# Reworked prologue and loop scheduling: scale and zero-point broadcast, row sums split into halves over two PSUM banks, and waits for the next pair of tiles moved ahead

A Trainium2 kernel in raw Bass, reviewed for correctness before it was run.

## The reference

~~~python
import numpy as np
import jax
import jax.numpy as jnp
def _softmax(x, axis=-1):
    return jax.nn.softmax(x, axis=axis)
def _gelu(x):
    return jax.nn.gelu(x, approximate=True)
def _silu(x):
    return jax.nn.silu(x)
def _sigmoid(x):
    return jax.nn.sigmoid(x)
def _layernorm(x, axis=-1, eps=1e-05):
    m = jnp.mean(x, axis=axis, keepdims=True)
    v = jnp.var(x, axis=axis, keepdims=True)
    return (x - m) / jnp.sqrt(v + eps)
def _scatter_add(tgt, idx, src, axis=0):
    return tgt.at[idx].add(src)
def _segment_sum(src, seg, n):
    return jax.ops.segment_sum(src, seg, n)
kernel_name = 'mk_adaln_ffn_d1_seqx_r4_6cd185'
def setup_inputs(seed: int=0):
    np.random.seed(seed)
    _w = jnp.asarray
    def _rec_inputs():
        import jax
        import jax.numpy as jnp
        _rk = jax.random.key(seed)
        x = -7.109e-05 + 0.9999 * jax.random.normal(jax.random.fold_in(_rk, 1), (64, 64, 1024), jnp.float32)
        _lenS = 64 - jax.random.randint(jax.random.fold_in(_rk, 7), (64,), 0, max(1, 64 // 4) + 1, jnp.int32)
        _lenS2 = 64 - jax.random.randint(jax.random.fold_in(_rk, 8), (64,), 0, max(1, 64 // 4) + 1, jnp.int32)
        itok_B_0_15 = jax.random.randint(jax.random.fold_in(_rk, 11), (64,), 0, 16, jnp.int32)
        return (x, itok_B_0_15)
    x, itok_B_0_15 = _rec_inputs()
    def _L0_cond_setup():
        import jax, jax.numpy as jnp
        import numpy as np
        NUM_CONDITIONS = 16
        IN_CH = 64
        OUT_CH = 64
        B = 64
        T = 1024
        key = jax.random.key(seed)
        k_x, k_w, k_c = jax.random.split(key, 3)
        x = jax.random.normal(k_x, (B, IN_CH, T), dtype=jnp.float32)
        bound = float(np.sqrt(6.0 / IN_CH))
        weights = jax.random.uniform(k_w, (NUM_CONDITIONS, IN_CH, OUT_CH), dtype=jnp.float32, minval=-bound, maxval=bound)
        condition = jax.random.randint(k_c, (B,), 0, NUM_CONDITIONS, dtype=jnp.int64)
        return {'x': x, 'weights': weights, 'condition': condition}
    _L0_cond_all = _L0_cond_setup()
    _L0_cond_in = {k: v for k, v in _L0_cond_all.items() if k in ('weights',)}
    del _L0_cond_all
    def _L0_ffn_setup():
        import jax, jax.numpy as jnp
        import numpy as np
        IN_FEATURES = 1024
        def _dequantize(qweight, scale, zero_point):
            N, K_packed = qweight.shape
            groups = K_packed // 3
            p = qweight.reshape(N, groups, 3)
            v0 = p[:, :, 0] & 63
            v1 = p[:, :, 0] >> 6 & 63
            v2 = p[:, :, 1] & 63
            v3 = p[:, :, 2] & 63
            unpacked = jnp.stack([v0, v1, v2, v3], axis=2).reshape(N, groups * 4)
            unpacked = unpacked[:, :IN_FEATURES]
            return (unpacked.astype(jnp.float32) - zero_point) * scale
        key = jax.random.key(seed)
        k1, k2, k3, k4, k5 = jax.random.split(key, 5)
        x = jax.random.normal(k1, (8, 512, 1024), dtype=jnp.float32)
        qweight = jax.random.randint(k2, (1024, 768), 0, 1024, dtype=jnp.int32)
        weight_scale = jax.random.uniform(k3, (1024, 1), dtype=jnp.float32) * 0.02 + 0.001
        weight_zero_point = jax.random.uniform(k4, (1024, 1), dtype=jnp.float32) * 63.0
        bias = jax.random.normal(k5, (1024,), dtype=jnp.float32)
        return {'x': x, 'qweight': qweight, 'weight_scale': weight_scale, 'weight_zero_point': weight_zero_point, 'bias': bias}
    _L0_ffn_all = _L0_ffn_setup()
    _L0_ffn_in = {k: v for k, v in _L0_ffn_all.items() if k in ('qweight', 'weight_scale', 'weight_zero_point', 'bias')}
    del _L0_ffn_all
    return {'x': x, 'itok_B_0_15': itok_B_0_15, 'L0_cond_weights': _L0_cond_in['weights'], 'L0_ffn_qweight': _L0_ffn_in['qweight'], 'L0_ffn_weight_scale': _L0_ffn_in['weight_scale'], 'L0_ffn_weight_zero_point': _L0_ffn_in['weight_zero_point'], 'L0_ffn_bias': _L0_ffn_in['bias']}
def reference(x, itok_B_0_15, L0_cond_weights, L0_ffn_qweight, L0_ffn_weight_scale, L0_ffn_weight_zero_point, L0_ffn_bias):
    import jax
    import jax.numpy as jnp
    def _L0_cond_ref(x, weights, condition):
        import jax, jax.numpy as jnp
        import numpy as np
        NUM_CONDITIONS = 16
        IN_CH = 64
        OUT_CH = 64
        B = 64
        T = 1024
        W = weights[condition]
        return jnp.einsum('bct,bcd->bdt', x, W)
    def _L0_ffn_ref(x, qweight, weight_scale, weight_zero_point, bias):
        import jax, jax.numpy as jnp
        import numpy as np
        IN_FEATURES = 1024
        def _dequantize(qweight, scale, zero_point):
            N, K_packed = qweight.shape
            groups = K_packed // 3
            p = qweight.reshape(N, groups, 3)
            v0 = p[:, :, 0] & 63
            v1 = p[:, :, 0] >> 6 & 63
            v2 = p[:, :, 1] & 63
            v3 = p[:, :, 2] & 63
            unpacked = jnp.stack([v0, v1, v2, v3], axis=2).reshape(N, groups * 4)
            unpacked = unpacked[:, :IN_FEATURES]
            return (unpacked.astype(jnp.float32) - zero_point) * scale
        w = _dequantize(qweight, weight_scale, weight_zero_point)
        return jnp.einsum('bsk,nk->bsn', x, w) + bias
    x = x + _L0_ffn_ref(_L0_cond_ref(x, L0_cond_weights, itok_B_0_15), L0_ffn_qweight, L0_ffn_weight_scale, L0_ffn_weight_zero_point, L0_ffn_bias)
    return x
_drawn_inputs = setup_inputs
def setup_inputs(seed=0):
    import zlib
    import numpy as np
    out = dict(_drawn_inputs(seed))
    spreads = {}
    factors = {}
    for name, (base, spread) in spreads.items():
        noise = np.random.default_rng([zlib.crc32(name.encode()), seed]).standard_normal(out[name].shape)
        drawn = base * np.exp(spread * noise) if base else spread * noise
        out[name] = jnp.asarray(drawn.astype(out[name].dtype))
    for name, factor in factors.items():
        out[name] = (out[name] * factor).astype(out[name].dtype)
    return out
~~~

## The kernel before

This version passed the check below.

~~~python
from contextlib import ExitStack
import concourse.bass as bass
from concourse import mybir
ALU = mybir.AluOpType
ACT = mybir.ActivationFunctionType
F32 = mybir.dt.float32
F32R = mybir.dt.float32r
BF16 = mybir.dt.bfloat16
I32 = mybir.dt.int32
I16 = mybir.dt.int16
P = 128
WARMUP = 5
QCENTER = 32.0
QMASK = 63
QBITS = 6
def adaln_ffn(nc: bass.Bass, x, cond, weights, qweight, scale, zero, bias, out):
    B, C, K = x.shape
    NCOND, _, S = weights.shape
    N, KP = qweight.shape
    assert C == S == P // 2 and N == K
    G = KP // 3
    KT = K // P
    NT = N // P
    H = 2
    NH = N // H
    TILES = B // 2
    RING = 4
    LEAD = 2
    PAIRS = [(j, j + 1) for j in range(0, RING, 2)]
    LOADLEAD = LEAD + RING
    TRIPS = TILES // RING
    assert TILES % RING == 0
    x_rows = x.rearrange("b c k -> (b c) k")
    out_rows = out.rearrange("b s n -> (b s) n")
    with ExitStack() as ctx:
        def sb(name, shape, dt):
            return ctx.enter_context(nc.sbuf_tensor(name, shape, dt))
        def psum(name, shape, dt):
            return ctx.enter_context(nc.psum_tensor(name, shape, dt))
        def sem(name):
            return ctx.enter_context(nc.semaphore(name))
        ids = sb("ids", [1, B], I32)
        x_sb = sb("x_sb", [P, RING, K], F32)
        w_sb = sb("w_sb", [P, RING, P], F32)
        y_hi = sb("y_hi", [P, RING, KT, P], F32R)
        y_lo = sb("y_lo", [P, RING, KT, P], F32R)
        qT = sb("qT", [P, KT, N], F32R)
        q_raw = sb("q_raw", [P, NT, KP], I32)
        q_int = sb("q_int", [P, 4, G, 4], I16)
        ident = sb("ident", [P, P], BF16)
        scale_row = sb("scale_row", [1, N], F32)
        zero_row = sb("zero_row", [1, N], F32)
        ones = sb("ones", [1, P], F32)
        scale_bc = sb("scale_bc", [P, N], F32)
        bias_bc = sb("bias_bc", [P, N], F32)
        zs_bc = sb("zs_bc", [P, N], F32)
        xsum = sb("xsum", [P, RING], F32)
        ysum = sb("ysum", [P, RING], F32)
        warm = sb("warm", [P, 512], BF16)
        junk = sb("junk", [P, 2, K], BF16)
        resid = sb("resid", [P, RING, N], F32)
        o_sb = sb("o_sb", [P, 2, N], F32)
        y_ps = psum("y_ps", [P, 2, 2, KT, S], F32)
        o_ps = psum("o_ps", [P, H, NH], F32)
        ysum_ps = psum("ysum_ps", [P, 512], F32)
        qt_ps = psum("qt_ps", [P, KT, P], BF16)
        qt_banks = [qt_ps[:, :, :], o_ps[:, 1, :].bitcast(BF16).rearrange("p (t n) -> p t n", t=KT)]
        scale_ps = [y_ps[:, 1, 0, :, :].rearrange("p t r -> p (t r)"), o_ps[:, 0, :]]
        zero_ps = [y_ps[:, 1, h, :, :].rearrange("p t r -> p (t r)") for h in range(H)]
        last_pieces = [(o_ps[:, 1, 0:NH // 2], NH, NH // 2),
                       (y_ps[:, 0, 0, :, :].rearrange("p t r -> p (t r)")[:, 0:NH // 2], NH + NH // 2, NH // 2)]
        ids_loaded = sem("ids_loaded")
        x_loaded = [sem(f"x_loaded{s}") for s in range(RING)]
        w_loaded = [sem(f"w_loaded{s}") for s in range(RING)]
        q_loaded = [sem(f"q_loaded{n}") for n in range(NT)]
        scale_loaded = sem("scale_loaded")
        zero_loaded = sem("zero_loaded")
        bias_loaded = sem("bias_loaded")
        w_zeroed = sem("w_zeroed")
        blank_ready = sem("blank_ready")
        ident_ready = sem("ident_ready")
        ones_ready = sem("ones_ready")
        row_ps_ready = sem("row_ps_ready")
        scale_ready = sem("scale_ready")
        zs_ready = sem("zs_ready")
        q_part = sem("q_part")
        qt_ps_ready = sem("qt_ps_ready")
        qt_ready = sem("qt_ready")
        warm_ready = sem("warm_ready")
        y_ps_ready = sem("y_ps_ready")
        y_hi_ready = sem("y_hi_ready")
        y_lo_ready = sem("y_lo_ready")
        xsum_ready = sem("xsum_ready")
        ysum_ps_ready = sem("ysum_ps_ready")
        ysum_ready = sem("ysum_ready")
        xbias_ready = sem("xbias_ready")
        resid_ready = sem("resid_ready")
        o_ps_ready = [sem(f"o_ps_ready{h}") for h in range(H)]
        scaled = [sem(f"scaled{h}") for h in range(H)]
        o_ready = [sem(f"o_ready{h}") for h in range(H)]
        o_stored = [[sem(f"o_stored{h}_{s}") for s in range(2)] for h in range(H)]
        block = ctx.enter_context(nc.Block())
        def x_arrived(eng, j, i):
            eng.wait_ge(x_loaded[j % RING], (i + j // RING + 1) * 16)
        def load_q(eng, n):
            eng.dma_start(q_raw[:, n, :], qweight[n * P:(n + 1) * P, :]).then_inc(q_loaded[n], 16)
        def load_row(eng, row, src, s):
            eng.dma_start(row[:], src.rearrange("n a -> a n")).then_inc(s, 16)
        @block.sync
        def _(sp):
            def load_x(j, i):
                t = i * RING + j
                sp.dma_start(x_sb[:, j % RING, :],
                             x_rows[bass.ds(t * P, P), :]).then_inc(x_loaded[j % RING], 16)
            def load_w(j, i):
                t = i * RING + j
                picked = [sp.value_load(ids[0:1, bass.ds(t * 2 + half, 1)], min_val=0, max_val=NCOND - 1)
                          for half in range(2)]
                for half in range(2):
                    rows = slice(half * S, (half + 1) * S)
                    sp.dma_start(w_sb[rows, j % RING, rows],
                                 weights[bass.ds(picked[half], 1), :, :].rearrange("a c s -> (a c) s")
                                 ).then_inc(w_loaded[j % RING], 16)
            def reload(j, i):
                old = i * RING + j - RING + 1
                sp.wait_ge(y_ps_ready, old * 2)
                sp.wait_ge(ysum_ps_ready, old)
                sp.wait_ge(xsum_ready, old)
                sp.wait_ge(xbias_ready, old)
                load_x(j, i)
                load_w(j, i)
            def store(j, i, h):
                t = i * RING + j
                sp.wait_ge(o_ready[h], t + 1)
                sp.dma_start(out_rows[bass.ds(t * P, P), h * NH:(h + 1) * NH],
                             o_sb[:, j % 2, h * NH:(h + 1) * NH]).then_inc(o_stored[h][j % 2], 16)
            def store_last():
                t = TILES - 1
                store(t % RING, t // RING, 0)
                for n, (_, col, width) in enumerate(last_pieces):
                    sp.wait_ge(o_ready[1], t + 1 + n)
                    sp.dma_start(out_rows[t * P:(t + 1) * P, col:col + width],
                                 o_sb[:, t % 2, col:col + width]).then_inc(o_stored[1][t % 2], 16)
            sp.dma_start(ids[:], cond.rearrange("(a b) -> a b", a=1)).then_inc(ids_loaded, 16)
            load_q(sp, 0)
            load_x(0, 0)
            sp.wait_ge(ids_loaded, 16)
            sp.wait_ge(w_zeroed, 1)
            load_w(0, 0)
            load_q(sp, 3)
            load_x(1, 0)
            load_w(1, 0)
            for n in range(4, NT):
                load_q(sp, n)
            sp.dma_start(bias_bc[:], bias.partition_broadcast(P)).then_inc(bias_loaded, 16)
            load_x(2, 0)
            load_w(2, 0)
            load_x(3, 0)
            load_w(3, 0)
            reload(4, 0)
            store(0, 0, 0)
            reload(5, 0)
            store(1, 0, 0)
            store(0, 0, 1)
            reload(6, 0)
            store(2, 0, 0)
            reload(7, 0)
            store(1, 0, 1)
            reload(8, 0)
            store(2, 0, 1)
            reload(9, 0)
            def step(pair, i, loads=True):
                if loads:
                    for j in pair:
                        reload(j + LOADLEAD, i)
                for j in pair:
                    for h in range(H):
                        store(j, i, h)
            for h in range(H):
                store(3, 0, h)
            with sp.Fori(1, TRIPS - 2) as i:
                for pair in PAIRS:
                    step(pair, i)
            step(PAIRS[0], TRIPS - 2)
            step(PAIRS[1], TRIPS - 2, loads=False)
            step(PAIRS[0], TRIPS - 1, loads=False)
            for h in range(H):
                store(2, TRIPS - 1, h)
            store_last()
            for h in range(H):
                for s in range(2):
                    stores = TILES // 2 + (len(last_pieces) - 1) * (h == 1 and s == (TILES - 1) % 2)
                    sp.wait_ge(o_stored[h][s], 16 * stores)
        @block.tensor
        def _(pe):
            def wait_mix(j, i):
                t = i * RING + j
                x_arrived(pe, j, i)
                pe.wait_ge(w_loaded[j % RING], (i + j // RING + 1) * 32)
                if not isinstance(t, int) or t >= 2:
                    pe.wait_ge(y_lo_ready, (t - 1) * 2)
            def mix(j, i):
                slot = j % RING
                Q = P // 2
                for kt in range(KT):
                    for part in range(2):
                        for half in range(2):
                            rows = slice(half * C, (half + 1) * C)
                            k0 = kt * P + part * Q
                            last = nc.tensor.matmul(y_ps[part * Q:(part + 1) * Q, j % 2, half, kt, :],
                                                    x_sb[rows, slot, k0:k0 + Q], w_sb[rows, slot, rows],
                                                    start=True, stop=True)
                            if kt == KT - 1 and part == 1:
                                last.then_inc(y_ps_ready, 1)
            def sum_y(j, i, paired=0):
                t = i * RING + j
                slot = j % RING
                pe.wait_ge(w_loaded[slot], (i + j // RING + 1) * 32)
                pe.wait_ge(xsum_ready, t + 1)
                if not isinstance(t, int) or t >= 1:
                    pe.wait_ge(ysum_ready, t - paired)
                nc.tensor.matmul(ysum_ps[:, slot:slot + 1], w_sb[:, slot, :], xsum[:, slot:slot + 1],
                                 start=True, stop=True).then_inc(ysum_ps_ready, 1)
            q_cols = q_int[:, :, :, :].rearrange("p n g j -> p n (g j)").bitcast(BF16)
            def transpose_q(n):
                pe.wait_ge(q_part, 3 * (n + 1))
                if n >= 2:
                    pe.wait_ge(qt_ready, n - 1)
                for kt in range(KT):
                    last = nc.tensor.transpose(qt_banks[n % 2][:, kt, :], q_cols[:, n % 4, kt * P:(kt + 1) * P],
                                               ident[:])
                last.then_inc(qt_ps_ready, 1)
            def wait_linear(j, i, h):
                t = i * RING + j
                if h == 0:
                    pe.wait_ge(y_lo_ready, t * 2 + 2)
                if not isinstance(t, int) or t >= 1:
                    pe.wait_ge(scaled[h], t)
            def linear(j, i, h):
                wait_linear(j, i, h)
                products(o_ps[:, h, :], h * NH, NH, j % RING).then_inc(o_ps_ready[h], 1)
            def products(bank, col, width, slot, kts=range(KT), parts=(y_hi, y_lo)):
                for kt in kts:
                    for part in parts:
                        last = nc.tensor.matmul(bank, part[:, slot, kt, :], qT[:, kt, col:col + width],
                                                start=(kt == 0 and part is y_hi),
                                                stop=(kt == KT - 1 and part is y_lo))
                return last
            def step(pair, i, mixes=True):
                if mixes:
                    for j in pair:
                        wait_mix(j + LEAD, i)
                    for paired, j in enumerate(pair):
                        sum_y(j + LEAD, i, paired)
                    for j in pair:
                        mix(j + LEAD, i)
                for j in pair:
                    for h in range(H):
                        linear(j, i, h)
            def keep_warm(times):
                for _ in range(times):
                    nc.tensor.matmul(ysum_ps[:], warm[:, 0:P], warm[:], start=True, stop=True)
            def spread(bank, row, h):
                nc.tensor.matmul(bank, ones[:], row[:, h * NH:(h + 1) * NH],
                                 start=True, stop=True).then_inc(row_ps_ready, 1)
            pe.wait_ge(warm_ready, 1)
            keep_warm(WARMUP)
            pe.wait_ge(ones_ready, 1)
            pe.wait_ge(scale_loaded, 16)
            spread(scale_ps[0], scale_row, 0)
            pe.wait_ge(ident_ready, 1)
            transpose_q(0)
            spread(scale_ps[1], scale_row, 1)
            transpose_q(1)
            wait_mix(0, 0)
            mix(0, 0)
            transpose_q(2)
            pe.wait_ge(zero_loaded, 16)
            pe.wait_ge(scale_ready, 1)
            for h in range(H):
                spread(zero_ps[h], zero_row, h)
            transpose_q(3)
            pe.wait_ge(scale_ready, 2)
            pe.wait_ge(qt_ready, 2)
            pe.wait_ge(y_hi_ready, 2)
            products(o_ps[:, 0, 0:2 * P], 0, 2 * P, 0, parts=(y_hi,))
            wait_linear(0, 0, 0)
            products(o_ps[:, 0, 0:2 * P], 0, 2 * P, 0, parts=(y_lo,))
            pe.wait_ge(zs_ready, 2)
            wait_mix(1, 0)
            mix(1, 0)
            transpose_q(4)
            pe.wait_ge(qt_ready, 4)
            products(o_ps[:, 0, 2 * P:NH], 2 * P, NH - 2 * P, 0).then_inc(o_ps_ready[0], 1)
            transpose_q(5)
            sum_y(0, 0)
            transpose_q(6)
            wait_linear(1, 0, 0)
            products(o_ps[:, 0, :], 0, NH, 1, range(KT // 2))
            transpose_q(7)
            products(o_ps[:, 0, :], 0, NH, 1, range(KT // 2, KT)).then_inc(o_ps_ready[0], 1)
            sum_y(1, 0)
            wait_mix(2, 0)
            mix(2, 0)
            pe.wait_ge(qt_ready, NT)
            linear(0, 0, 1)
            sum_y(2, 0)
            linear(2, 0, 0)
            wait_mix(3, 0)
            mix(3, 0)
            sum_y(3, 0)
            linear(1, 0, 1)
            wait_mix(4, 0)
            mix(4, 0)
            sum_y(4, 0)
            linear(2, 0, 1)
            wait_mix(5, 0)
            mix(5, 0)
            sum_y(5, 0)
            for h in range(H):
                linear(3, 0, h)
            with pe.Fori(1, TRIPS - 1) as i:
                for pair in PAIRS:
                    step(pair, i)
            step(PAIRS[0], TRIPS - 1)
            for h in range(H):
                linear(RING - 2, TRIPS - 1, h)
            linear(RING - 1, TRIPS - 1, 0)
            pe.wait_ge(scaled[1], TILES - 1)
            for bank, col, width in last_pieces:
                products(bank, col, width, RING - 1).then_inc(o_ps_ready[1], 1)
        @block.scalar
        def _(act):
            def sum_x(j, i):
                x_arrived(act, j, i)
                if not isinstance(i, int) or i * RING + j >= RING:
                    act.wait_ge(ysum_ps_ready, i * RING + j - RING + 1)
                nc.scalar.activation(junk[:, j % 2, :], x_sb[:, j % RING, :], ACT.Copy,
                                     accum_out=xsum[:, j % RING:j % RING + 1]).then_inc(xsum_ready, 1)
            def high(j, i):
                t = i * RING + j
                for half in range(2):
                    act.wait_ge(y_ps_ready, t * 2 + half + 1)
                    cols = slice(half * S, (half + 1) * S)
                    nc.scalar.activation(y_hi[:, j % RING, :, cols], y_ps[:, j % 2, half, :, :],
                                         ACT.Copy).then_inc(y_hi_ready, 1)
            def copy_ysum(j, i):
                t = i * RING + j
                act.wait_ge(ysum_ps_ready, t + 1)
                if not isinstance(t, int) or t >= RING:
                    act.wait_ge(resid_ready, t - RING + 1)
                slot = j % RING
                nc.scalar.activation(ysum[:, slot:slot + 1], ysum_ps[:, slot:slot + 1],
                                     ACT.Copy, scale=-1.0).then_inc(ysum_ready, 1)
            def place_q(n):
                act.wait_ge(qt_ps_ready, n + 1)
                nc.scalar.activation(qT[:, :, n * P:(n + 1) * P], qt_banks[n % 2].bitcast(I16), ACT.Copy,
                                     bias=-QCENTER).then_inc(qt_ready, 1)
            def place_scale(h):
                act.wait_ge(row_ps_ready, h + 1)
                nc.scalar.activation(scale_bc[:, h * NH:(h + 1) * NH], scale_ps[h], ACT.Copy).then_inc(scale_ready, 1)
            load_row(act, scale_row, scale, scale_loaded)
            load_row(act, zero_row, zero, zero_loaded)
            load_q(act, 1)
            load_q(act, 2)
            place_scale(0)
            place_q(0)
            place_scale(1)
            place_q(1)
            high(0, 0)
            place_q(2)
            place_q(3)
            sum_x(0, 0)
            high(1, 0)
            place_q(4)
            sum_x(1, 0)
            place_q(5)
            copy_ysum(0, 0)
            place_q(6)
            sum_x(2, 0)
            place_q(7)
            copy_ysum(1, 0)
            high(2, 0)
            copy_ysum(2, 0)
            sum_x(3, 0)
            high(3, 0)
            copy_ysum(3, 0)
            sum_x(4, 0)
            def step(pair, i, sums=True):
                for j in pair:
                    high(j + LEAD, i)
                for j in pair:
                    copy_ysum(j + LEAD, i)
                if sums:
                    for j in pair:
                        sum_x(j + 2 * LEAD, i)
            high(4, 0)
            copy_ysum(4, 0)
            sum_x(5, 0)
            high(5, 0)
            copy_ysum(5, 0)
            for t in range(6, 8):
                sum_x(t, 0)
            with act.Fori(1, TRIPS - 1) as i:
                for pair in PAIRS:
                    step(pair, i)
            step(PAIRS[0], TRIPS - 1, sums=False)
        @block.vector
        def _(dve):
            def unpack_q(n):
                dve.wait_ge(q_loaded[n], 16)
                words = q_raw[:, n, :].bitcast(I16).rearrange("p (g w e) -> p g w e", w=3, e=2)
                to = q_int[:, n % 4, :, :]
                if n >= 4:
                    dve.wait_ge(qt_ps_ready, n - 3)
                nc.vector.tensor_scalar(to[:, :, 0], words[:, :, 0, 0], QMASK, None,
                                        ALU.bitwise_and).then_inc(q_part, 1)
                nc.vector.tensor_scalar(to[:, :, 1], words[:, :, 0, 0], QBITS, QMASK,
                                        ALU.logical_shift_right, ALU.bitwise_and).then_inc(q_part, 1)
                nc.vector.tensor_scalar(to[:, :, 2:4], words[:, :, 1:3, 0], QMASK, None,
                                        ALU.bitwise_and).then_inc(q_part, 1)
            def low(j, i):
                t = i * RING + j
                for half in range(2):
                    dve.wait_ge(y_hi_ready, t * 2 + half + 1)
                    cols = slice(half * S, (half + 1) * S)
                    nc.vector.tensor_tensor(y_lo[:, j % RING, :, cols], y_ps[:, j % 2, half, :, :],
                                            y_hi[:, j % RING, :, cols].bitcast(F32),
                                            ALU.subtract).then_inc(y_lo_ready, 1)
            def residual(j, i):
                t = i * RING + j
                dve.wait_ge(xbias_ready, t + 1)
                dve.wait_ge(ysum_ready, t + 1)
                nc.vector.scalar_tensor_tensor(resid[:, j % RING, :], zs_bc[:], ysum[:, j % RING:j % RING + 1],
                                               resid[:, j % RING, :], ALU.mult, ALU.add).then_inc(resid_ready, 1)
            def scale_out(j, i, h):
                t = i * RING + j
                cols = slice(h * NH, (h + 1) * NH)
                dve.wait_ge(o_ps_ready[h], t + 1)
                if not isinstance(i, int):
                    dve.wait_ge(o_stored[h][j % 2], (i * (RING // 2) + j // 2) * 16)
                elif t >= 2:
                    dve.wait_ge(o_stored[h][j % 2], t // 2 * 16)
                nc.vector.tensor_tensor(o_sb[:, j % 2, cols], o_ps[:, h, :], scale_bc[:, cols],
                                        ALU.mult).then_inc(scaled[h], 1)
            def add_residual(j, i, h):
                t = i * RING + j
                cols = slice(h * NH, (h + 1) * NH)
                dve.wait_ge(scaled[h], t + 1)
                dve.wait_ge(resid_ready, t + 1)
                nc.vector.tensor_tensor(o_sb[:, j % 2, cols], o_sb[:, j % 2, cols],
                                        resid[:, j % RING, cols], ALU.add).then_inc(o_ready[h], 1)
            def finish(j, i, h):
                scale_out(j, i, h)
                add_residual(j, i, h)
            def place_zs(h):
                cols = slice(h * NH, (h + 1) * NH)
                dve.wait_ge(row_ps_ready, 2 + h + 1)
                dve.wait_ge(scale_ready, h + 1)
                nc.vector.scalar_tensor_tensor(zs_bc[:, cols], zero_ps[h], QCENTER, scale_bc[:, cols],
                                               ALU.subtract, ALU.mult).then_inc(zs_ready, 1)
            nc.vector.memset(warm[:], 0.0).then_inc(warm_ready, 1)
            nc.vector.memset(ones[:], 1.0).then_inc(ones_ready, 1)
            for n in range(NT // 2):
                unpack_q(n)
            low(0, 0)
            for h in range(H):
                place_zs(h)
            for n in range(4, NT - 1):
                unpack_q(n)
            low(1, 0)
            scale_out(0, 0, 0)
            unpack_q(NT - 1)
            scale_out(1, 0, 0)
            low(2, 0)
            dve.wait_ge(zs_ready, 2)
            for j in range(2):
                residual(j, 0)
                add_residual(j, 0, 0)
            finish(0, 0, 1)
            residual(2, 0)
            finish(2, 0, 0)
            low(3, 0)
            finish(1, 0, 1)
            low(4, 0)
            finish(2, 0, 1)
            low(5, 0)
            residual(3, 0)
            for h in range(H):
                finish(3, 0, h)
            def step(pair, i, lows=True):
                if lows:
                    for j in pair:
                        low(j + LEAD, i)
                for j in pair:
                    residual(j, i)
                    for h in range(H):
                        finish(j, i, h)
            with dve.Fori(1, TRIPS - 1) as i:
                for pair in PAIRS:
                    step(pair, i)
            step(PAIRS[0], TRIPS - 1)
            residual(2, TRIPS - 1)
            for h in range(H):
                finish(2, TRIPS - 1, h)
            residual(RING - 1, TRIPS - 1)
            finish(RING - 1, TRIPS - 1, 0)
            t = TILES - 1
            dve.wait_ge(o_stored[1][t % 2], t // 2 * 16)
            for n, (bank, col, width) in enumerate(last_pieces):
                cols = slice(col, col + width)
                dve.wait_ge(o_ps_ready[1], t + 1 + n)
                nc.vector.tensor_tensor(o_sb[:, t % 2, cols], bank, scale_bc[:, cols], ALU.mult).then_inc(scaled[1], 1)
                dve.wait_ge(scaled[1], t + 1 + n)
                nc.vector.tensor_tensor(o_sb[:, t % 2, cols], o_sb[:, t % 2, cols], resid[:, t % RING, cols],
                                        ALU.add).then_inc(o_ready[1], 1)
        @block.gpsimd
        def _(pool):
            nc.gpsimd.memset(w_sb[:], 0.0).then_inc(w_zeroed, 1)
            nc.gpsimd.memset(ident[:], 0.0).then_inc(blank_ready, 1)
            pool.wait_ge(blank_ready, 1)
            nc.gpsimd.affine_select(out=ident[:], in_=ident[:], compare_op=ALU.not_equal, fill=1.0, base=0,
                                    pattern=[[-1, P]], channel_multiplier=1).then_inc(ident_ready, 1)
            pool.wait_ge(bias_loaded, 16)
            pool.wait_ge(q_part, 3 * NT)
            def add_bias(j, i):
                x_arrived(pool, j, i)
                if not isinstance(i, int) or i * RING + j >= RING:
                    for h in range(H):
                        pool.wait_ge(o_ready[h], i * RING + j - RING + 1)
                nc.gpsimd.tensor_tensor(resid[:, j % RING, :], x_sb[:, j % RING, :], bias_bc[:],
                                        ALU.add).then_inc(xbias_ready, 1)
            for j in range(RING):
                add_bias(j, 0)
            with pool.Fori(1, TRIPS) as i:
                for j in range(RING):
                    add_bias(j, i)
_INS = ['x', 'itok_B_0_15', 'L0_cond_weights', 'L0_ffn_qweight', 'L0_ffn_weight_scale',
        'L0_ffn_weight_zero_point', 'L0_ffn_bias']
def kernel(**inputs):
    import numpy as _np
    import concourse.bacc as _bacc
    from concourse import mybir as _mybir
    from concourse.bass_utils import run_bass_kernel_spmd as _run
    nc = _bacc.Bacc("TRN2", target_bir_lowering=False, num_devices=1)
    arrays, args = {}, []
    for name in _INS:
        a = _np.ascontiguousarray(inputs[name])
        arrays[f"in_{name}_dram"] = a
        args.append(nc.dram_tensor(f"in_{name}_dram", a.shape, _mybir.dt.from_np(a.dtype), kind="ExternalInput").ap())
    args.append(nc.dram_tensor("out_0_dram", inputs["x"].shape, _mybir.dt.float32, kind="ExternalOutput").ap())
    adaln_ffn(nc, *args)
    r = _run(nc, [arrays], core_ids=[0])
    return r.results[0]["out_0_dram"]
~~~

## The change

The change aims to keep TensorE busier in the prologue and at pair boundaries. The zero points now arrive by a broadcast DMA into `zs_bc`, and the scale row is spread by two matmuls through the `ysum_ps` bank, where VectorE copies it out. In the steady loop each tile's row sum becomes two 64-row matmuls into two separate banks, the idle transpose bank being the second. The waits for the next pair's loads and sums move in front of the last K-tile of the current pair, so the next pair's matmuls can follow at once.

~~~diff
--- before.py
+++ after.py
@@ -8,9 +8,9 @@
 BF16 = mybir.dt.bfloat16
 I32 = mybir.dt.int32
 I16 = mybir.dt.int16
 P = 128
-WARMUP = 5
+WARMUP = 9
 QCENTER = 32.0
 QMASK = 63
 QBITS = 6
 def adaln_ffn(nc: bass.Bass, x, cond, weights, qweight, scale, zero, bias, out):
@@ -48,9 +48,8 @@
         q_raw = sb("q_raw", [P, NT, KP], I32)
         q_int = sb("q_int", [P, 4, G, 4], I16)
         ident = sb("ident", [P, P], BF16)
         scale_row = sb("scale_row", [1, N], F32)
-        zero_row = sb("zero_row", [1, N], F32)
         ones = sb("ones", [1, P], F32)
         scale_bc = sb("scale_bc", [P, N], F32)
         bias_bc = sb("bias_bc", [P, N], F32)
         zs_bc = sb("zs_bc", [P, N], F32)
@@ -63,11 +62,10 @@
         y_ps = psum("y_ps", [P, 2, 2, KT, S], F32)
         o_ps = psum("o_ps", [P, H, NH], F32)
         ysum_ps = psum("ysum_ps", [P, 512], F32)
         qt_ps = psum("qt_ps", [P, KT, P], BF16)
+        ysum_banks = [ysum_ps[:, :], qt_ps[:, :, :].bitcast(F32).rearrange("p t n -> p (t n)")]
         qt_banks = [qt_ps[:, :, :], o_ps[:, 1, :].bitcast(BF16).rearrange("p (t n) -> p t n", t=KT)]
-        scale_ps = [y_ps[:, 1, 0, :, :].rearrange("p t r -> p (t r)"), o_ps[:, 0, :]]
-        zero_ps = [y_ps[:, 1, h, :, :].rearrange("p t r -> p (t r)") for h in range(H)]
         last_pieces = [(o_ps[:, 1, 0:NH // 2], NH, NH // 2),
                        (y_ps[:, 0, 0, :, :].rearrange("p t r -> p (t r)")[:, 0:NH // 2], NH + NH // 2, NH // 2)]
         ids_loaded = sem("ids_loaded")
         x_loaded = [sem(f"x_loaded{s}") for s in range(RING)]
@@ -79,9 +77,9 @@
         w_zeroed = sem("w_zeroed")
         blank_ready = sem("blank_ready")
         ident_ready = sem("ident_ready")
         ones_ready = sem("ones_ready")
-        row_ps_ready = sem("row_ps_ready")
+        scale_ps_ready = sem("scale_ps_ready")
         scale_ready = sem("scale_ready")
         zs_ready = sem("zs_ready")
         q_part = sem("q_part")
         qt_ps_ready = sem("qt_ps_ready")
@@ -103,10 +101,8 @@
         def x_arrived(eng, j, i):
             eng.wait_ge(x_loaded[j % RING], (i + j // RING + 1) * 16)
         def load_q(eng, n):
             eng.dma_start(q_raw[:, n, :], qweight[n * P:(n + 1) * P, :]).then_inc(q_loaded[n], 16)
-        def load_row(eng, row, src, s):
-            eng.dma_start(row[:], src.rearrange("n a -> a n")).then_inc(s, 16)
         @block.sync
         def _(sp):
             def load_x(j, i):
                 t = i * RING + j
@@ -123,9 +119,9 @@
                                  ).then_inc(w_loaded[j % RING], 16)
             def reload(j, i):
                 old = i * RING + j - RING + 1
                 sp.wait_ge(y_ps_ready, old * 2)
-                sp.wait_ge(ysum_ps_ready, old)
+                sp.wait_ge(ysum_ps_ready, old * 2)
                 sp.wait_ge(xsum_ready, old)
                 sp.wait_ge(xbias_ready, old)
                 load_x(j, i)
                 load_w(j, i)
@@ -141,10 +137,10 @@
                     sp.wait_ge(o_ready[1], t + 1 + n)
                     sp.dma_start(out_rows[t * P:(t + 1) * P, col:col + width],
                                  o_sb[:, t % 2, col:col + width]).then_inc(o_stored[1][t % 2], 16)
             sp.dma_start(ids[:], cond.rearrange("(a b) -> a b", a=1)).then_inc(ids_loaded, 16)
-            load_q(sp, 0)
             load_x(0, 0)
+            sp.dma_start(scale_row[:], scale.rearrange("n a -> a n")).then_inc(scale_loaded, 16)
             sp.wait_ge(ids_loaded, 16)
             sp.wait_ge(w_zeroed, 1)
             load_w(0, 0)
             load_q(sp, 3)
@@ -152,20 +148,21 @@
             load_w(1, 0)
             for n in range(4, NT):
                 load_q(sp, n)
             sp.dma_start(bias_bc[:], bias.partition_broadcast(P)).then_inc(bias_loaded, 16)
+            sp.dma_start(zs_bc[:], zero.rearrange("n a -> (n a)").partition_broadcast(P)).then_inc(zero_loaded, 16)
             load_x(2, 0)
             load_w(2, 0)
             load_x(3, 0)
             load_w(3, 0)
             reload(4, 0)
+            reload(5, 0)
             store(0, 0, 0)
-            reload(5, 0)
+            reload(6, 0)
+            store(0, 0, 1)
             store(1, 0, 0)
-            store(0, 0, 1)
-            reload(6, 0)
+            reload(7, 0)
             store(2, 0, 0)
-            reload(7, 0)
             store(1, 0, 1)
             reload(8, 0)
             store(2, 0, 1)
             reload(9, 0)
@@ -211,17 +208,17 @@
                                                     x_sb[rows, slot, k0:k0 + Q], w_sb[rows, slot, rows],
                                                     start=True, stop=True)
                             if kt == KT - 1 and part == 1:
                                 last.then_inc(y_ps_ready, 1)
-            def sum_y(j, i, paired=0):
+            def sum_y(j, i):
                 t = i * RING + j
                 slot = j % RING
                 pe.wait_ge(w_loaded[slot], (i + j // RING + 1) * 32)
                 pe.wait_ge(xsum_ready, t + 1)
                 if not isinstance(t, int) or t >= 1:
-                    pe.wait_ge(ysum_ready, t - paired)
+                    pe.wait_ge(ysum_ready, t)
                 nc.tensor.matmul(ysum_ps[:, slot:slot + 1], w_sb[:, slot, :], xsum[:, slot:slot + 1],
-                                 start=True, stop=True).then_inc(ysum_ps_ready, 1)
+                                 start=True, stop=True).then_inc(ysum_ps_ready, 2)
             q_cols = q_int[:, :, :, :].rearrange("p n g j -> p n (g j)").bitcast(BF16)
             def transpose_q(n):
                 pe.wait_ge(q_part, 3 * (n + 1))
                 if n >= 2:
@@ -245,62 +242,79 @@
                         last = nc.tensor.matmul(bank, part[:, slot, kt, :], qT[:, kt, col:col + width],
                                                 start=(kt == 0 and part is y_hi),
                                                 stop=(kt == KT - 1 and part is y_lo))
                 return last
-            def step(pair, i, mixes=True):
+            def wait_pair(pair, i):
+                for j in pair:
+                    wait_mix(j + LEAD, i)
+                    pe.wait_ge(xsum_ready, i * RING + j + LEAD + 1)
+                pe.wait_ge(ysum_ready, i * RING + pair[0] + LEAD)
+            def sum_y_halves(j):
+                slot = j % RING
+                for half in range(2):
+                    rows = slice(half * C, (half + 1) * C)
+                    last = nc.tensor.matmul(ysum_banks[half][rows, slot:slot + 1], w_sb[rows, slot, rows],
+                                            xsum[rows, slot:slot + 1], start=True, stop=True)
+                    last.then_inc(ysum_ps_ready, 1)
+            def step(pair, i, mixes=True, ahead=True):
                 if mixes:
                     for j in pair:
-                        wait_mix(j + LEAD, i)
-                    for paired, j in enumerate(pair):
-                        sum_y(j + LEAD, i, paired)
+                        sum_y_halves(j + LEAD)
                     for j in pair:
                         mix(j + LEAD, i)
-                for j in pair:
-                    for h in range(H):
-                        linear(j, i, h)
+                a, b = pair
+                for h in range(H):
+                    linear(a, i, h)
+                linear(b, i, 0)
+                pe.wait_ge(scaled[1], i * RING + b)
+                products(o_ps[:, 1, :], NH, NH, b % RING, range(KT - 1))
+                if ahead:
+                    wait_pair((a + LEAD, b + LEAD), i)
+                products(o_ps[:, 1, :], NH, NH, b % RING, range(KT - 1, KT)).then_inc(o_ps_ready[1], 1)
             def keep_warm(times):
                 for _ in range(times):
                     nc.tensor.matmul(ysum_ps[:], warm[:, 0:P], warm[:], start=True, stop=True)
-            def spread(bank, row, h):
-                nc.tensor.matmul(bank, ones[:], row[:, h * NH:(h + 1) * NH],
-                                 start=True, stop=True).then_inc(row_ps_ready, 1)
+            def spread_scale(h):
+                pe.wait_ge(scale_loaded, 16)
+                if h:
+                    pe.wait_ge(scale_ready, h)
+                nc.tensor.matmul(ysum_ps[:], ones[:], scale_row[:, h * NH:(h + 1) * NH],
+                                 start=True, stop=True).then_inc(scale_ps_ready, 1)
+            def left_half(kts):
+                return products(o_ps[:, 0, :], 0, NH, 1, kts)
             pe.wait_ge(warm_ready, 1)
             keep_warm(WARMUP)
-            pe.wait_ge(ones_ready, 1)
-            pe.wait_ge(scale_loaded, 16)
-            spread(scale_ps[0], scale_row, 0)
             pe.wait_ge(ident_ready, 1)
             transpose_q(0)
-            spread(scale_ps[1], scale_row, 1)
+            keep_warm(2)
             transpose_q(1)
             wait_mix(0, 0)
             mix(0, 0)
+            pe.wait_ge(ones_ready, 1)
+            spread_scale(0)
             transpose_q(2)
-            pe.wait_ge(zero_loaded, 16)
-            pe.wait_ge(scale_ready, 1)
-            for h in range(H):
-                spread(zero_ps[h], zero_row, h)
-            transpose_q(3)
-            pe.wait_ge(scale_ready, 2)
             pe.wait_ge(qt_ready, 2)
             pe.wait_ge(y_hi_ready, 2)
             products(o_ps[:, 0, 0:2 * P], 0, 2 * P, 0, parts=(y_hi,))
             wait_linear(0, 0, 0)
             products(o_ps[:, 0, 0:2 * P], 0, 2 * P, 0, parts=(y_lo,))
-            pe.wait_ge(zs_ready, 2)
+            transpose_q(3)
             wait_mix(1, 0)
             mix(1, 0)
             transpose_q(4)
             pe.wait_ge(qt_ready, 4)
             products(o_ps[:, 0, 2 * P:NH], 2 * P, NH - 2 * P, 0).then_inc(o_ps_ready[0], 1)
+            spread_scale(1)
+            wait_linear(1, 0, 0)
+            left_half(range(0, 3))
             transpose_q(5)
+            pe.wait_ge(scale_ready, 2)
             sum_y(0, 0)
+            left_half(range(3, 6))
             transpose_q(6)
-            wait_linear(1, 0, 0)
-            products(o_ps[:, 0, :], 0, NH, 1, range(KT // 2))
+            left_half(range(6, KT)).then_inc(o_ps_ready[0], 1)
+            sum_y(1, 0)
             transpose_q(7)
-            products(o_ps[:, 0, :], 0, NH, 1, range(KT // 2, KT)).then_inc(o_ps_ready[0], 1)
-            sum_y(1, 0)
             wait_mix(2, 0)
             mix(2, 0)
             pe.wait_ge(qt_ready, NT)
             linear(0, 0, 1)
@@ -316,14 +330,17 @@
             linear(2, 0, 1)
             wait_mix(5, 0)
             mix(5, 0)
             sum_y(5, 0)
-            for h in range(H):
-                linear(3, 0, h)
+            linear(3, 0, 0)
+            pe.wait_ge(scaled[1], 3)
+            products(o_ps[:, 1, :], NH, NH, 3, range(KT - 1))
+            wait_pair(PAIRS[0], 1)
+            products(o_ps[:, 1, :], NH, NH, 3, range(KT - 1, KT)).then_inc(o_ps_ready[1], 1)
             with pe.Fori(1, TRIPS - 1) as i:
                 for pair in PAIRS:
                     step(pair, i)
-            step(PAIRS[0], TRIPS - 1)
+            step(PAIRS[0], TRIPS - 1, ahead=False)
             for h in range(H):
                 linear(RING - 2, TRIPS - 1, h)
             linear(RING - 1, TRIPS - 1, 0)
             pe.wait_ge(scaled[1], TILES - 1)
@@ -333,9 +350,9 @@
         def _(act):
             def sum_x(j, i):
                 x_arrived(act, j, i)
                 if not isinstance(i, int) or i * RING + j >= RING:
-                    act.wait_ge(ysum_ps_ready, i * RING + j - RING + 1)
+                    act.wait_ge(ysum_ps_ready, (i * RING + j - RING + 1) * 2)
                 nc.scalar.activation(junk[:, j % 2, :], x_sb[:, j % RING, :], ACT.Copy,
                                      accum_out=xsum[:, j % RING:j % RING + 1]).then_inc(xsum_ready, 1)
             def high(j, i):
                 t = i * RING + j
@@ -345,33 +362,36 @@
                     nc.scalar.activation(y_hi[:, j % RING, :, cols], y_ps[:, j % 2, half, :, :],
                                          ACT.Copy).then_inc(y_hi_ready, 1)
             def copy_ysum(j, i):
                 t = i * RING + j
-                act.wait_ge(ysum_ps_ready, t + 1)
+                act.wait_ge(ysum_ps_ready, (t + 1) * 2)
                 if not isinstance(t, int) or t >= RING:
                     act.wait_ge(resid_ready, t - RING + 1)
                 slot = j % RING
                 nc.scalar.activation(ysum[:, slot:slot + 1], ysum_ps[:, slot:slot + 1],
                                      ACT.Copy, scale=-1.0).then_inc(ysum_ready, 1)
+            def copy_ysum_halves(j, i):
+                t = i * RING + j
+                slot = j % RING
+                act.wait_ge(resid_ready, t - RING + 1)
+                for half in range(2):
+                    rows = slice(half * C, (half + 1) * C)
+                    act.wait_ge(ysum_ps_ready, t * 2 + half + 1)
+                    last = nc.scalar.activation(ysum[rows, slot:slot + 1], ysum_banks[half][rows, slot:slot + 1],
+                                                ACT.Copy, scale=-1.0)
+                last.then_inc(ysum_ready, 1)
             def place_q(n):
                 act.wait_ge(qt_ps_ready, n + 1)
                 nc.scalar.activation(qT[:, :, n * P:(n + 1) * P], qt_banks[n % 2].bitcast(I16), ACT.Copy,
                                      bias=-QCENTER).then_inc(qt_ready, 1)
-            def place_scale(h):
-                act.wait_ge(row_ps_ready, h + 1)
-                nc.scalar.activation(scale_bc[:, h * NH:(h + 1) * NH], scale_ps[h], ACT.Copy).then_inc(scale_ready, 1)
-            load_row(act, scale_row, scale, scale_loaded)
-            load_row(act, zero_row, zero, zero_loaded)
-            load_q(act, 1)
-            load_q(act, 2)
-            place_scale(0)
+            for n in range(3):
+                load_q(act, n)
             place_q(0)
-            place_scale(1)
             place_q(1)
             high(0, 0)
             place_q(2)
+            sum_x(0, 0)
             place_q(3)
-            sum_x(0, 0)
             high(1, 0)
             place_q(4)
             sum_x(1, 0)
             place_q(5)
@@ -389,9 +409,9 @@
             def step(pair, i, sums=True):
                 for j in pair:
                     high(j + LEAD, i)
                 for j in pair:
-                    copy_ysum(j + LEAD, i)
+                    copy_ysum_halves(j + LEAD, i)
                 if sums:
                     for j in pair:
                         sum_x(j + 2 * LEAD, i)
             high(4, 0)
@@ -452,37 +472,44 @@
                                         resid[:, j % RING, cols], ALU.add).then_inc(o_ready[h], 1)
             def finish(j, i, h):
                 scale_out(j, i, h)
                 add_residual(j, i, h)
-            def place_zs(h):
-                cols = slice(h * NH, (h + 1) * NH)
-                dve.wait_ge(row_ps_ready, 2 + h + 1)
-                dve.wait_ge(scale_ready, h + 1)
-                nc.vector.scalar_tensor_tensor(zs_bc[:, cols], zero_ps[h], QCENTER, scale_bc[:, cols],
-                                               ALU.subtract, ALU.mult).then_inc(zs_ready, 1)
+            def place_scale(h):
+                dve.wait_ge(scale_ps_ready, h + 1)
+                nc.vector.tensor_copy(scale_bc[:, h * NH:(h + 1) * NH], ysum_ps[:]).then_inc(scale_ready, 1)
             nc.vector.memset(warm[:], 0.0).then_inc(warm_ready, 1)
             nc.vector.memset(ones[:], 1.0).then_inc(ones_ready, 1)
-            for n in range(NT // 2):
+            for n in range(3):
                 unpack_q(n)
             low(0, 0)
-            for h in range(H):
-                place_zs(h)
-            for n in range(4, NT - 1):
-                unpack_q(n)
+            unpack_q(3)
+            place_scale(0)
+            unpack_q(4)
+            unpack_q(5)
             low(1, 0)
+            dve.wait_ge(scale_ready, 1)
             scale_out(0, 0, 0)
-            unpack_q(NT - 1)
+            place_scale(1)
+            unpack_q(6)
+            unpack_q(7)
+            dve.wait_ge(zero_loaded, 16)
+            dve.wait_ge(scale_ready, 2)
+            nc.vector.scalar_tensor_tensor(zs_bc[:], zs_bc[:], QCENTER, scale_bc[:],
+                                           ALU.subtract, ALU.mult).then_inc(zs_ready, 1)
             scale_out(1, 0, 0)
+            dve.wait_ge(zs_ready, 1)
+            residual(0, 0)
             low(2, 0)
-            dve.wait_ge(zs_ready, 2)
-            for j in range(2):
-                residual(j, 0)
-                add_residual(j, 0, 0)
+            add_residual(0, 0, 0)
             finish(0, 0, 1)
+            residual(1, 0)
+            add_residual(1, 0, 0)
+            scale_out(2, 0, 0)
+            low(3, 0)
+            scale_out(1, 0, 1)
             residual(2, 0)
-            finish(2, 0, 0)
-            low(3, 0)
-            finish(1, 0, 1)
+            add_residual(2, 0, 0)
+            add_residual(1, 0, 1)
             low(4, 0)
             finish(2, 0, 1)
             low(5, 0)
             residual(3, 0)
~~~

## The check

The check is the build for the chip, then a run in the instruction-level simulator with its race detector on. The run must end, and the outputs must be finite and agree with the reference within bounds. The ways it can end:

A. it passes
B. a data race: two accesses to the same memory (SBUF, PSUM or DRAM) that nothing orders, a PSUM bank conflict among them
C. a semaphore race: a wait that different increments can meet, or an increment or clear that is not ordered with a wait and can change what the wait sees
D. deadlock or hang: instructions wait on each other for ever, whether the build finds the cycle, the simulator stops, or the run times out
E. NaN or inf turns up in an output or on the way
F. wrong values: finite, but they differ from the reference by more than the check allows
G. a read of memory that was never written or still holds another tile's data, or an access out of bounds
H. the build refuses the kernel: no space, an operand or instruction that the hardware rules do not allow, or a check of the builder such as low-precision accumulation
I. the chip stops the program with an error

## The review, before the run

**Row sums and `ysum_ps_ready` (highest risk).**
- Tiles 0–5 use `sum_y` with `.then_inc(ysum_ps_ready, 2)`. Tiles 6–31 use `sum_y_halves`, which adds 1 twice. Every tile therefore adds 2, always from PE in program order.
- All consumers were rescaled: `reload` waits `old * 2`, `sum_x` waits `(i * RING + j - RING + 1) * 2`, `copy_ysum` waits `(t + 1) * 2`, and the halves wait `t * 2 + half + 1`. The switch at tile 6 agrees on PE and ACT.
- An increment of 2 on a compute instruction is unusual, since the Trainium skill's main page speaks of compute semaphores stepping by 1. A builder refusal is a small risk.

**Banks.**
- Half 0 writes `ysum_ps` rows 0–63 and half 1 writes the `qt_ps` bank rows 64–127, so the two row tiles never share a bank.
- `qt_ps` is last read by `place_q(6)`, and PE has passed `pe.wait_ge(qt_ready, NT)`.
- ACT runs `high` for both tiles before `copy_ysum_halves`. `high` waits for `mix`, which PE issues after all four half matmuls, so ACT cannot read a bank that PE is writing.
- The next writes follow `pe.wait_ge(ysum_ready, i * RING + pair[0] + LEAD)`, which covers both copies of the previous pair.
- Only the second half copy increments `ysum_ready`. ACT is FIFO, and the kernel's counted waits already rely on in-order completion.

**Scale and zero.**
- `place_scale(0)` reads `ysum_ps` after `scale_ps_ready` 1. `spread_scale(1)` waits `scale_ready` 1, and `sum_y(0, 0)` follows `scale_ready` 2.
- `scale_bc` is now written and read on VectorE. Waits on `scale_ready` 1 and 2 stand before the first reads.
- The in-place `zs_bc` update waits `zero_loaded` 16, and `zs_ready` 1 precedes `residual(0, 0)`.
- No wait on the removed `row_ps_ready` or on `zs_ready` 2 remains.

**Hoisted waits, cycle check.**
- `step(PAIRS[0], i)` waits for tiles 4i+4 and 4i+5, and `step(PAIRS[1], i)` for 4i+6 and 4i+7. These are exactly the tiles mixed by the following step. `PAIRS[0], 1` is primed before the loop, and `ahead=False` ends at tiles 30 and 31.
- While PE holds back `o_ps_ready[1]` for tile 4i+1, it needs `y_lo_ready` 2(4i+4), which is `low(4i+3)`. VectorE does this first in its step, after tile 4i-1, whose products are already signalled.
- It needs `xsum_ready` 4i+6. ACT reaches this after the copy of 4i+3, which needs `resid_ready` 4i, that is `residual(4i-1)`, already issuable.
- The load of 4i+5 needs `xbias_ready` 4i+2, hence `o_ready` 4i-2, and that tile is finished. The other pair closes the same way one step earlier. There is no cycle.

**Prologue order.**
- VectorE's `scale_out(2, 0, 0)` needs `store(0, 0, 0)`, now behind `reload(5, 0)`. That needs `y_ps_ready` 4, `ysum_ps_ready` 4, `xsum_ready` 2 and `xbias_ready` 2, none of which depends on tile 2's output.
- `finish(2, 0, 1)` needs `store(0, 0, 1)` behind `reload(6, 0)`, which needs `sum_y(2, 0)`, already issued.
- `scaled` and `o_ready` still rise in tile order per half: `[0]` 0, 1, 2, 3 and `[1]` 0, 1, 2, 3.
- `unpack_q(6)` and `unpack_q(7)` need `qt_ps_ready` 3 and 4, both reached by then.

**Accumulation.** `left_half` runs in three pieces in `o_ps[:, 0]`. The transposes and sums between them go to `o_ps[:, 1]`, `qt_ps` and `ysum_ps`, so no start flag clears the group. The split at `KT - 1` is safe for the same reason.

**Values and shapes.** `w_sb` is block diagonal, so the two 64×64 products equal the full one. `(zero - 32) * scale` is unchanged. The `BF16` to `F32` bitcast gives [128, 512], exactly one bank. Only written columns are read.

**Least trusted place:** `sum_y` and `sum_y_halves` with their mixed increments and the reuse of the `qt_ps` bank.

Chances: A 82%, B 5%, C 2%, D 3%, E 1%, F 1%, G 1%, H 4%, I 1%.

Forecast: A.

## The result

The version passed the check. It also gave the right result on a Trainium2 chip.

## Why

The run shows that the build, the race detector, the comparison and a chip run all went through. No variant with a part left out is shown, so every slip below is read from the code and marked "not run".

**Rescaled counter.** Every tile adds 2 to `ysum_ps_ready`. Tiles 0–5 do it through `.then_inc(ysum_ps_ready, 2)`, and tiles 6–31 through two increments of 1 in `sum_y_halves`. All increments come from TensorE in program order, so a count of 2n means that n tiles are summed.

One place where the doubled wait matters is `sp.wait_ge(ysum_ps_ready, old * 2)` in the prologue. For `reload(5, 0)`, `old` is 2. An undoubled wait would be met by tile 0's increment of 2 alone. The other three waits of that reload do not depend on `sum_y(1, 0)`, so `w_sb` slot 1 could be overwritten before that sum reads it (not run).

**Two banks for the halves.** Half 0 writes rows 0–63 of `ysum_ps`. Half 1 writes rows 64–127 of the `qt_ps` bank. The transposes are finished with that bank, because TensorE passed `pe.wait_ge(qt_ready, NT)` before the loop.

The first half copy waits only for `t * 2 + half + 1`, which does not cover the pair's second tile writing the same bank. The order in ScalarE's `step` covers it. Both `high` calls come first, and they wait for `mix` results that TensorE issues after all four half sums. With the copies moved in front of `high`, ScalarE could read `ysum_ps` while TensorE wrote the next tile's half there, a bank conflict (not run). The next pair's writes are held back by `pe.wait_ge(ysum_ready, i * RING + pair[0] + LEAD)`.

**Waits moved ahead.** In code order, TensorE's `step(PAIRS[0], i)` first issues the sums and mixes of tiles 4i+2 and 4i+3. It then holds back `o_ps_ready[1]` of tile 4i+1 until tiles 4i+4 and 4i+5 are ready.
- VectorE issues `low` for 4i+2 and 4i+3 before it touches the outputs of 4i.
- ScalarE's copies of 4i+2 and 4i+3 need residuals of tiles up to 4i-1 only.
- The load of 4i+5 stands one step earlier on the sync queue and needs `o_ready` 4i-2.

Each thing TensorE waits for thus depends only on work it has already signalled. The priming call `wait_pair(PAIRS[0], 1)` covers tiles 6 and 7. Had it named `PAIRS[1]`, it would have asked for `ysum_ready` 8. That needs the sums of tiles 6 and 7, which stand later in TensorE's own stream, so it would have been a deadlock (not run).

**Shared `ysum_ps` in the prologue.** The warm-up, both scale spreads and the early row sums use one bank. `place_scale` waits on `scale_ps_ready`, the second spread waits for `scale_ready` 1, and `pe.wait_ge(scale_ready, 2)` stands before `sum_y(0, 0)`. Without that last wait the sum could write the bank while VectorE copies from it (not run).

**Numbers.** `w_sb` is zeroed and filled only in its two diagonal blocks, so two 64-row products equal the full one. The zero-point formula is the same, now in place in `zs_bc` after `zero_loaded` 16. The `left_half` pieces share one accumulation in `o_ps[:, 0, :]`, and the work between them goes to other banks.

**Not settled.** Which of the waits are needed and which are merely safe is not shown. Nor is it shown whether the version is faster.

## On a chip

A simulator pass leaves open whether the chip's own timing brings two engines into one PSUM bank and quadrant at once; the Trainium skill's page "PSUM — Partial Sum Buffer" says that this raises an error and mostly gives colliding readers wrong data. Here the chip gave the right result, which agrees with the ordering read from the code but does not prove it for every timing.

## The review in hindsight

The review was right. The deciding step was to trace `wait_pair` by tile number across all engines, and to find that everything TensorE waits for while holding back `o_ps_ready[1]` depends on tiles already signalled. The second was the remark that ScalarE "runs `high` for both tiles before `copy_ysum_halves`". That closes a gap which the counts alone leave open.

Two small weaknesses remain. "The other pair closes the same way one step earlier" is stated without numbers. Counted out, `step(PAIRS[1], i)` waits for `low` of tile 4i+5, which VectorE issues first in its matching step, and for loads issued in `step(PAIRS[0], i)`, so the statement holds. The review also checked that the doubled waits agree without saying which of them carries weight. The prologue's `reload(5, 0)` is such a place.

The worry about an increment of 2 on a compute instruction did not come true: the build accepted it.

## What to carry to other kernels

When a change alters how much one unit of work adds to a semaphore, check each wait on it, above all in the prologue, where other waits may not cover for it. When waits are moved ahead of a signal, list by tile number what each awaited event needs, and confirm that none of it lies behind the withheld signal or later in the waiter's own stream. When one PSUM bank serves several writers, look for an order that covers the whole bank and not just the bytes read, since the Trainium skill's PSUM page counts a collision by bank and quadrant.
